# A change to a kernel

A Trainium2 kernel in Tile. Each change is traced through the code before it is run; then its result is given, and at the end why.

## The inputs

From the reference program:

~~~python
kernel_name = 'mk_cond_resid_d1_seqx_r2_c37050'
_drawn_inputs = setup_inputs
def setup_inputs(seed: int=0):
    np.random.seed(seed)
    _w = jnp.asarray
    def _rec_inputs():
        import jax
        import jax.numpy as jnp
        _rk = jax.random.key(seed)
        x = 7.22e-05 + 1 * jax.random.normal(jax.random.fold_in(_rk, 1), (8, 512, 1024), jnp.float32)
        _lenS = 512 - jax.random.randint(jax.random.fold_in(_rk, 7), (8,), 0, max(1, 512 // 4) + 1, jnp.int32)
        _lenS2 = 512 - jax.random.randint(jax.random.fold_in(_rk, 8), (8,), 0, max(1, 512 // 4) + 1, jnp.int32)
        cond_2048 = jax.random.bernoulli(jax.random.fold_in(_rk, 11), 0.5063, (8, 1024)).astype(jnp.float32)
        return (x, cond_2048)
    x, cond_2048 = _rec_inputs()
    def _L0_cond_setup():
        import jax, jax.numpy as jnp
        import numpy as np
        NH = 8
        NEG = -1e+30
        key = jax.random.key(seed)
        k1, k2, k3, k4 = jax.random.split(key, 4)
        B, D, T = (4, 512, 1024)
        x = jax.random.normal(k1, (B, D, T), dtype=jnp.float32)
        mask = jax.random.randint(k2, (B, T), 0, 2).astype(jnp.float32)
        lim = float(np.sqrt(6.0 / (D + D)))
        Wq = jax.random.uniform(k3, (D, D), dtype=jnp.float32, minval=-lim, maxval=lim)
        Wo = jax.random.uniform(k4, (D, D), dtype=jnp.float32, minval=-lim, maxval=lim)
        return {'x': x, 'mask': mask, 'Wq': Wq, 'Wo': Wo}
    _L0_cond_all = _L0_cond_setup()
    _L0_cond_in = {k: v for k, v in _L0_cond_all.items() if k in ('Wq', 'Wo')}
    del _L0_cond_all
    return {'x': x, 'cond_2048': cond_2048, 'L0_cond_Wq': _L0_cond_in['Wq'], 'L0_cond_Wo': _L0_cond_in['Wo']}
def setup_inputs(seed=0):
    import zlib
    import numpy as np
    out = dict(_drawn_inputs(seed))
    spreads = {}
    factors = {}
    for name, (base, spread) in spreads.items():
        noise = np.random.default_rng([zlib.crc32(name.encode()), seed]).standard_normal(out[name].shape)
        drawn = base * np.exp(spread * noise) if base else spread * noise
        out[name] = jnp.asarray(drawn.astype(out[name].dtype))
    for name, factor in factors.items():
        out[name] = (out[name] * factor).astype(out[name].dtype)
    return out
~~~

## The kernel

This version passes the check below. Parts that the changes do not touch are left out, as marked.

~~~python
import math
from collections import deque
from contextlib import ExitStack
import concourse.bass as bass
import concourse.tile as tile
from concourse import mybir
from concourse.masks import make_identity
from concourse._compat import with_exitstack
F32 = mybir.dt.float32
I32 = mybir.dt.int32
AF = mybir.ActivationFunctionType
ALU = mybir.AluOpType
AX = mybir.AxisListType
PSUM = bass.MemoryType.PSUM
DRAM = bass.MemoryType.DRAM
NH = 8
NEG = -1e30
BIG = 3.0e38
Q = 32
NK = 576
TINY = 1e-26
@with_exitstack
def attention_of_all_tokens(ctx, tc, x, mask, out, ident, wqT, woT):
    nc = tc.nc
    B, D, T = x.shape
    P = 128
    DK = D // NH
    SCALE = 1.0 / math.sqrt(DK)
    ND = D // P
    NT = T // P
    NB = 512
    NN = T // NB
    G = NB // P
    A = P // Q
    sb = ctx.enter_context(tc.tile_pool(name="gsb", bufs=2))
    ps = ctx.enter_context(tc.tile_pool(name="gps", bufs=2, space=PSUM))
    dr = ctx.enter_context(tc.tile_pool(name="gdr", bufs=2, space=DRAM))
    def bank(name):
        return ps.tile([P, NB], F32, tag="t", name=name, bufs=4)
    xs, cqs, ncs, npens = {}, {}, {}, {}
    def load_batch(b):
        xs[b] = []
        for c in range(ND):
            xt = sb.tile([P, T], F32, tag="x", name=f"x_{b}_{c}", bufs=ND)
            nc.sync.dma_start(xt, x[b, c * P : (c + 1) * P, :])
            xs[b].append(xt)
    def load_mask(b):
        cq = sb.tile([P, NT], F32, tag="cq", name=f"cq_{b}")
        with nc.allow_non_contiguous_dma(reason="a column of the mask"):
            nc.sync.dma_start(cq, mask[b].rearrange("(t p) -> p t", p=P))
        n = sb.tile([P, NB], F32, tag="nc", name=f"nc_{b}")
# ... lines 52 to 57 left out
        npen = sb.tile([P, T], F32, tag="npen", name=f"npen_{b}")
# ... lines 59 to 62 left out
    def prep_tasks(b, pr):
        nm = f"{b}_{pr}"
        qT = sb.tile([P, T], F32, tag="qT", name=f"qT_{nm}", bufs=1)
        def project(n):
# ... lines 67 to 79 left out
            for h in range(2):
                rows = slice(h * DK, (h + 1) * DK)
                q2 = sb.tile([P, T], F32, tag="q2", name=f"q2_{nm}_{h}", bufs=3)
# ... lines 83 to 85 left out
                k2 = sb.tile([P, NB], F32, tag="k2", name=f"k2_{nm}_{h}", bufs=3)
                nc.gpsimd.tensor_tensor(k2, q2[:, 0:NB], ncs[b], ALU.mult)
                q2s[b, pr, h], k2s[b, pr, h] = q2, k2
        def values():
            v = sb.tile([P, T], F32, tag="v", name=f"v_{nm}", bufs=1)
            nc.vector.transpose(
                v.rearrange("p (j b) -> p b j", j=Q), qT.rearrange("p (b j) -> p b j", j=Q)
            )
            vds[b, pr] = dr.tile([P, T], F32, tag="vd", name=f"vd_{nm}", bufs=3)
            nc.sync.dma_start(vds[b, pr], v)
        return [lambda n=n: project(n) for n in range(NN)] + [values]
    vds = {}
    def spread(b, pr, h):
        if (b, pr) not in vds:
            return
        v4 = sb.tile([P, DK, T // Q], F32, tag="v4", name=f"v4_{b}_{pr}_{h}", bufs=2)
        for a in range(A):
            nc.sync.dma_start(
                v4[a * Q : (a + 1) * Q, :, :].rearrange("i (d j) b -> i d (j b)", d=2),
                vds[b, pr][h * DK : (h + 1) * DK, :].rearrange("(d i) n -> i d n", i=Q),
            )
        v4s[b, pr, h] = v4
    es, rs, sums, ris, tes, rbs, cTs, avs = {}, {}, {}, {}, {}, {}, {}, {}
    def scores(u):
        b, pr, h, c = u
        nm = "%d_%d_%d_%d" % u
        q2, k2 = q2s[b, pr, h], k2s[b, pr, h]
        s = ps.tile([P, T], F32, tag="s", name=f"s_{nm}")
        for r in range(2):
            at = (c * P + r * NB) % T
            nc.tensor.matmul(
                s[:, r * NB : (r + 1) * NB],
                q2[r * DK : (r + 1) * DK, at : at + P],
                k2[r * DK : (r + 1) * DK, :],
                start=True,
                stop=True,
            )
        if c == 0:
            sums[b, pr, h] = sb.tile([P, NT], F32, tag="sum", name=f"sum_{nm}")
            rs[b, pr, h] = sb.tile([P, T // Q, NT, Q], F32, tag="r", name=f"r_{nm}")
        e = sb.tile([P, T], F32, tag="e", name=f"e_{nm}", bufs=3)
        least = sb.tile([P, 1], F32, tag="least", name=f"least_{nm}", bufs=4)
        nc.vector.tensor_tensor_reduce(
            e, s, npens[b], cqs[b][:, c : c + 1], BIG, ALU.add, ALU.min, least
        )
        nc.scalar.activation(
            e, e, AF.Exp, bias=least, scale=-1.0, accum_out=sums[b, pr, h][:, c : c + 1]
        )
        es[u] = e
    def turn(u):
        b, pr, h, c = u
        nc.vector.transpose(
            rs[b, pr, h][:, :, c, :], es.pop(u).rearrange("p (b j) -> p b j", j=Q)
        )
    def invert(head):
        ris[head] = sb.tile([P, NT], F32, tag="ri", name="ri_%d_%d_%d" % head)
        nc.vector.reciprocal(ris[head], sums.pop(head))
    def shares(head):
# ... lines 144 to 148 left out
        rt = sb.tile([NT, P], F32, tag="rt", name=f"rt_{nm}")
        nc.scalar.copy(rt, pt[:NT, :P])
        row = dr.tile([NT, P], F32, tag="row", name=f"row_{nm}")
        nc.sync.dma_start(row, rt)
        if h == 0:
            rbs[b, pr] = sb.tile([P, T], F32, tag="rb", name=f"rb_{nm}", bufs=1)
# ... lines 155 to 158 left out
    def attend(head, part):
# ... lines 160 to 178 left out
        rows = slice(h * DK, (h + 1) * DK)
        if h == 0:
            tes[b, pr] = [
                sb.tile([P, NT, A, Q], F32, tag=f"te{m}", name=f"te{m}_{nm}", bufs=1)
                for m in range(2)
            ]
            cTs[b, pr] = [
                sb.tile([P, NB], F32, tag="cT", name=f"cT_{nm}_{n}", bufs=10) for n in range(NN)
# ... lines 187 to 206 left out
    def output(b, ec, n):
        nm = f"{b}_{ec}_{n}"
        cols = slice(n * NB, (n + 1) * NB)
        xr = sb.tile([P, NB], F32, tag="xr", name=f"xr_{nm}")
        nc.sync.dma_start(xr, x[b, ec * P : (ec + 1) * P, cols])
        po = bank(f"po_{nm}")
        for dc in range(ND):
            nc.tensor.matmul(
                po,
                woT[:, dc, ec * P : (ec + 1) * P],
                cTs[b, dc][n],
                start=(dc == 0),
                stop=(dc == ND - 1),
            )
        o = sb.tile([P, NB], F32, tag="o", name=f"o_{nm}")
        nc.scalar.copy(o, po)
        nc.gpsimd.tensor_tensor(o, o, xr, ALU.add)
        nc.scalar.dma_start(out[b, ec * P : (ec + 1) * P, cols], o)
# ... lines 225 to 227 left out
    with tc.manual_schedule():
# ... lines 229 to 235 left out
        for i in range(len(heads) + 1):
# ... lines 237 to 247 left out
            for s in range(NT // 2):
                for c in (2 * s, 2 * s + 1):
                    if head:
                        scores((*head, c))
                    if last:
                        turn(last)
                        if last[3] == NT - 1:
                            invert(last[:3])
                    last = (*head, c) if head else None
                if s in (1, 2) and before:
                    attend(before, s - 1)
                    if s == 2 and order.index(before[:2]) + 1 < len(order):
                        spread(*order[order.index(before[:2]) + 1], before[2])
                if s in (0, 3):
                    if preps:
                        preps.popleft()()
                    if outs and not (head and head[2] == 0):
                        outs.popleft()()
                if s == 0 and before:
                    shares(before)
        while outs:
            outs.popleft()()
def attention_of_kept_tokens(ctx, tc, x, mask, wq, wo, out, ident, wqT, woT, verdict, flag):
    nc = tc.nc
    B, D, T = x.shape
    P = 128
    DK = D // NH
    SCALE = 1.0 / math.sqrt(DK)
    ND = D // P
    NT = T // P
    NB = 512
    NN = T // NB
    G = NB // P
    A = P // Q
    NQ = 4
    KH = NK // 2
    sizes = [min(P, NK - c * P) for c in range(-(-NK // P))]
    NC = len(sizes)
    LAST = NC - 1
    assert sizes[LAST] == DK == P // 2
    W = NC * P
    sb = ctx.enter_context(tc.tile_pool(name="fsb", bufs=2))
    ps = ctx.enter_context(tc.tile_pool(name="fps", bufs=2, space=PSUM))
    dr = ctx.enter_context(tc.tile_pool(name="fdr", bufs=2, space=DRAM))
    keep = ctx.enter_context(tc.tile_pool(name="keep", bufs=1))
    count = keep.tile([P, NK], F32, name="count")
    quadrant = keep.tile([P, A], F32, name="quadrant")
    within = keep.tile([P, Q], F32, name="within")
    key = keep.tile([P, NC], F32, name="key")
    kept = keep.tile([P, B], F32, name="kept")
    origin = keep.tile([P, B, NT], I32, name="origin")
    placed = keep.tile([P, B, NT], F32, name="placed")
    block_origin = keep.tile([P, B, NT], I32, name="block_origin")
    pads = keep.tile([P, B, NC], F32, name="pads")
    pens = keep.tile([P, B, NC], F32, name="pens")
    low = keep.tile([P, 2, LAST], F32, name="low")
    lowest = keep.tile([P, DK], F32, name="lowest")
    sums = [keep.tile([P, 2, NC], F32, name=f"sums_{i}") for i in range(2)]
    ris = [keep.tile([P, Q], F32, name=f"ris_{i}") for i in range(2)]
    ranks = dr.tile([B * NT, P], F32, name="ranks", bufs=1)
    def bank(name):
        return ps.tile([P, NB], F32, tag="t", name=name, bufs=4)
    weights = {}
    xs, xbars, xmeans, xds, xins, xcs, valids, searches = {}, {}, {}, {}, {}, {}, {}, {}
    stores = [[], []]
    def load_batch(b, queue=None):
        features = x[b].rearrange("(p d) t -> d p t", d=ND)
        xs[b] = []
        for r in range(NN):
            xs[b].append(sb.tile([P, ND, NB], F32, tag="x", name=f"x_{b}_{r}", bufs=NN))
            for d in range(ND):
                (queue or nc.sync).dma_start(
                    xs[b][r][:, d, :], features[d][..., r * NB : (r + 1) * NB]
                )
    def queries_of(b):
        valid = sb.tile([P, NK], F32, tag="valid", name=f"valid_{b}")
        nc.gpsimd.tensor_scalar(valid, count, kept[:, b : b + 1], None, ALU.is_lt)
        part = sb.tile([P, KH], F32, tag="part", name=f"part_{b}")
        for r in range(2):
            rows = slice(r * DK, (r + 1) * DK)
            nc.gpsimd.tensor_copy(part[rows, :], valid[rows, r * KH : (r + 1) * KH])
        valids[b] = valid, part
    def turn_first(i):
        r, at = divmod(i * P, NB)
        pt = bank(f"xt_0_{i}")
        for d in range(ND):
            nc.tensor.transpose(pt[:, d * P : (d + 1) * P], xs[0][r][:, d, at : at + P], ident)
        if i == 0:
            xds[0] = dr.tile([T, D], F32, tag="xd", name="xd_0")
        tag = "oc" if i < NC else "xin"
        xt = sb.tile([P, D], F32, tag=tag, name=f"xt_0_{i}", bufs=NC)
        nc.scalar.copy(
            xt.rearrange("p (a d f) -> p a d f", a=A, d=ND),
            pt.rearrange("p (d a f) -> p a d f", d=ND, a=A),
        )
        nc.gpsimd.dma_start(xds[0][i * P : (i + 1) * P, :], xt)
    def mean_first():
        xbars[0] = sb.tile([P, ND, NN], F32, tag="xbar", name="xbar_0")
        for r in range(NN):
            nc.vector.tensor_reduce(xbars[0][:, :, r], xs[0][r], axis=AX.X, op=ALU.add)
    def turn(b, i):
        n = T // NQ
        r, at = divmod(i * n, NB)
        if i == 0:
            xds[b] = dr.tile([T, D], F32, tag="xd", name=f"xd_{b}")
        xt = sb.tile([P, n // Q, P], F32, tag="xt", name=f"xt_{b}_{i}", bufs=2)
        nc.vector.transpose(
            xt.rearrange("p k (d f) -> p k d f", d=ND),
            xs[b][r][:, :, at : at + n].rearrange("p d (k t) -> p k d t", t=Q),
        )
        def store():
            for a in range(A):
                to = xds[b][i * n : (i + 1) * n, a * P : (a + 1) * P]
                nc.sync.dma_start(
                    to.rearrange("(k t) c -> t k c", t=Q), xt[a * Q : (a + 1) * Q, :, :]
                )
        stores[1].append(store)
    def add_features(b, i):
        r, d = divmod(i, ND)
        if i == 0:
            xbars[b] = sb.tile([P, ND, NN], F32, tag="xbar", name=f"xbar_{b}")
        junk = sb.tile([P, NB], F32, tag="junka", name=f"junka_{b}_{i}", bufs=1)
        nc.scalar.activation(junk, xs[b][r][:, d, :], AF.Copy, accum_out=xbars[b][:, d, r : r + 1])
    def mean_of(b):
        total = sb.tile([P, ND], F32, tag="total", name=f"total_{b}")
        nc.vector.tensor_tensor(total, xbars[b][:, :, 0], xbars[b][:, :, 1], ALU.add)
        xmeans[b] = sb.tile([P, ND, A], F32, tag="mean", name=f"mean_{b}")
        nc.vector.tensor_tensor(
            xmeans[b],
            total.unsqueeze(2).to_broadcast([P, ND, A]),
            quadrant.unsqueeze(1).to_broadcast([P, ND, A]),
            ALU.mult,
        )
    def place_ranks(b):
        rank = sb.tile([P, T], F32, tag="rank", name=f"rank_{b}", bufs=1)
        found = sb.tile([P, NC], F32, tag="found", name=f"found_{b}")
        source = sb.tile([P, NC], I32, tag="source", name=f"source_{b}")
        searches[b] = rank, found, source
    def load_ranks(b, queue=None):
        place_ranks(b)
        (queue or nc.sync).dma_start(
            searches[b][0],
            ranks[b * NT : (b + 1) * NT, :].rearrange("c p -> (c p)").partition_broadcast(P),
        )
    def search(b, i):
        rank, found, source = searches[b]
        junk = sb.tile([P, T], F32, tag="junk", name=f"junk_{b}_{i}", bufs=1)
        col = slice(i, i + 1)
        n = T - i * P
        nc.vector.tensor_scalar(
            junk[:, :n], rank[:, i * P :], key[:, col], 0.0, ALU.is_le, ALU.add, accum_out=found[:, col]
        )
        nc.vector.tensor_scalar(
            source[:, col], found[:, col], float(i * P), float(T - 1), ALU.add, ALU.min
        )
    def gather(b, i):
        n = sizes[i]
        if i == 0:
            xins[b] = []
        xin = sb.tile([P, D], F32, tag="xin", name=f"xin_{b}_{i}", bufs=NC)
        nc.gpsimd.indirect_dma_start(
            out=xin[:n, :],
            out_offset=None,
            in_=xds[b],
            in_offset=bass.IndirectOffsetOnAxis(ap=searches[b][2][:n, i : i + 1], axis=0),
        )
        xins[b].append(xin)
# ... lines 415 to 427 left out
    def put_mean(b):
        xcs[b] = sb.tile([P, ND, NK], F32, tag="xc", name=f"xc_{b}", bufs=1)
        pm = bank(f"mean_{b}")
        for d in range(ND):
            nc.tensor.matmul(
                pm[d * Q : (d + 1) * Q, :A], within, xmeans[b][:, d, :], start=True, stop=True
            )
        nc.vector.tensor_scalar(xcs[b][:, :, NK - 1], pm[:, :A], 1.0 / T, None, ALU.mult)
    qTs, vs, tops, biases = {}, {}, {}, {}
    def project(pair, hf):
        b, pr = pair
        nm = f"{b}_{pr}"
        if hf == 0:
            qTs[pair] = sb.tile([P, W], F32, tag="qT", name=f"qT_{nm}", bufs=4)
        qT = qTs[pair]
        cols = slice(hf * KH, (hf + 1) * KH)
        pq = bank(f"pq_{nm}_{hf}")
        for d in range(ND):
            nc.tensor.matmul(
                pq[:, :KH],
                wqT[:, d, pr * P : (pr + 1) * P],
                xcs[b][:, d, cols],
                start=(d == 0),
                stop=(d == ND - 1),
            )
        nc.scalar.copy(qT[:, cols], pq[:, :KH])
        if hf == 1:
            nc.scalar.copy(qT[:, NK:W], pq[:, KH - DK : KH])
    def values(pair):
        nm = "%d_%d" % pair
        qT = qTs[pair]
        v = sb.tile([P, NC, P], F32, tag="v", name=f"v_{nm}", bufs=4)
        for at, n in ((0, LAST), (LAST, 1)):
            pt = bank(f"v_{nm}_{at}")
            for i in range(n):
                c = at + i
                nc.tensor.transpose(
                    pt[:, i * P : (i + 1) * P], qT[:, c * P : (c + 1) * P], ident
                )
            nc.scalar.copy(
                v[:, at : at + n, :], pt[:, : n * P].rearrange("p (c d) -> p c d", d=P)
            )
        vs[pair] = v
        sq = sb.tile([P, NC, P], F32, tag="sq", name=f"sq_{nm}", bufs=1)
        nc.scalar.activation(sq, v, AF.Square)
        lengths = sb.tile([P, 2 * NC], F32, tag="len", name=f"len_{nm}")
        nc.vector.tensor_reduce(
            lengths,
            sq.rearrange("p c (h d) -> p (c h) d", h=2),
            axis=AX.X,
            op=ALU.add,
        )
        tops[pair] = sb.tile([P, 1], F32, tag="top", name=f"top_{nm}")
        nc.vector.tensor_reduce(tops[pair], lengths, axis=AX.X, op=ALU.max)
    def bias_of(pair):
        b, pr = pair
        pt = bank(f"top_{b}_{pr}")
        nc.tensor.transpose(pt[:, :P], tops.pop(pair).to_broadcast([P, P]), ident)
        m = sb.tile([P, 1], F32, tag="m", name=f"m_{b}_{pr}")
        nc.vector.tensor_reduce(m, pt[:, :P], axis=AX.X, op=ALU.max)
        nc.vector.tensor_scalar(m, m, -SCALE, None, ALU.mult)
        biases[pair] = sb.tile([P, NC], F32, tag="bias", name=f"bias_{b}_{pr}")
        nc.vector.tensor_scalar(biases[pair], pens[:, b, :], m, None, ALU.add)
    es, rbs, cTs = {}, {}, {}
    def scores(pair, c):
        qT, nm = qTs[pair], "%d_%d_%d" % (*pair, c)
        heads = [slice(h * DK, (h + 1) * DK) for h in range(2)]
        keys = slice(c * P, c * P + sizes[c])
        if c < LAST:
            e = sb.tile([P, 2, 2, KH], F32, tag="e", name=f"e_{nm}", bufs=6)
        else:
            e = sb.tile([P, 1, 2, KH], F32, tag="el", name=f"el_{nm}")
            s = ps.tile([P, 2, NB], F32, tag="s", name=f"s_{nm}")
        for hf in range(2):
            queries = slice(hf * KH, (hf + 1) * KH)
            to = slice(0, P)
            if c < LAST:
                s = ps.tile([P, 2, NB], F32, tag="s", name=f"s_{nm}_{hf}")
            else:
                to = slice(hf * DK, (hf + 1) * DK)
            for h in range(2):
                nc.tensor.matmul(
                    s[to, h, :KH], qT[heads[h], keys], qT[heads[h], queries], start=True, stop=True
                )
            if c < LAST or hf == 1:
                nc.scalar.activation(
                    e[:, hf if c < LAST else 0, :, :],
                    s[:, :, :KH],
                    AF.Exp,
                    bias=biases[pair][:, c : c + 1],
                    scale=SCALE,
                )
        es[pair, c] = e
    def add_up(pair, c):
        b, pr = pair
        valid, part = valids[b]
        e = es[pair, c]
        for h in range(2):
            junk = sb.tile([P, T], F32, tag="junk", name=f"junk_{b}_{pr}_{c}_{h}", bufs=1)
# ... lines 527 to 537 left out
    def weigh(pair, av, c, hf):
        v, e = vs[pair], es[pair, c]
        for h in range(2):
            head = slice(h * DK, (h + 1) * DK)
            keys = slice(0, P) if c < LAST else slice(hf * DK, (hf + 1) * DK)
            nc.tensor.matmul(
                av[head, :KH],
                v[keys, c, head],
                e[keys, hf if c < LAST else 0, h, :],
                start=(c == 0),
                stop=(c == LAST),
            )
    def attend(pair):
        nm = "%d_%d" % pair
        av = [bank(f"av_{nm}_{hf}") for hf in range(2)]
        for c in range(NC):
            for hf in range(2):
                weigh(pair, av[hf], c, hf)
        cT = sb.tile([P, NK], F32, tag="cT", name=f"cT_{nm}", bufs=ND + 3)
        for hf in range(2):
            nc.scalar.copy(cT[:, hf * KH : (hf + 1) * KH], av[hf][:, :KH])
        cTs[pair] = cT
    def attend_last(pair):
        nm = "%d_%d" % pair
        inv = inverses(pair)
        cTs[pair] = sb.tile([P, NK], F32, tag="cT", name=f"cT_{nm}", bufs=ND + 3)
# ... lines 564 to 573 left out
    def spread(pair, inv):
        rb = rbs[pair] = sb.tile([P, W], F32, tag="rb", name="rb_%d_%d" % pair)
# ... lines 576 to 587 left out
    def inverses(pair):
        b, pr = pair
        acc, ri = sums[pr % 2], ris[pr % 2]
        for h in range(2):
            nc.vector.tensor_tensor(acc[:, h, :], acc[:, h, :], pads[:, b, :], ALU.add)
        nc.vector.tensor_tensor(low, low, acc[:, :, :LAST], ALU.min)
        nc.vector.tensor_scalar(acc[:, :, :LAST], acc[:, :, :LAST], TINY, None, ALU.max)
        inv = ri[:, : 2 * NC].rearrange("p (h c) -> p h c", h=2)
        nc.vector.reciprocal(inv[:, :, :LAST], acc[:, :, :LAST])
        nc.vector.tensor_copy(inv[:, :, LAST], acc[:, :, LAST])
        return inv
    def invert(pair):
# ... lines 600 to 602 left out
        rt = sb.tile([P, Q], F32, tag="rt", name=f"rt_{b}_{pr}")
        nc.vector.transpose(rt, ri)
        row = dr.tile([2, NC, A, Q], F32, tag="row", name=f"row_{b}_{pr}")
# ... lines 606 to 609 left out
        rb = sb.tile([P, W], F32, tag="rb", name=f"rb_{b}_{pr}")
        for h in range(2):
            nc.sync.dma_start(
                rb[h * DK : (h + 1) * DK, :],
                row[h].rearrange("c a j -> (c a j)").partition_broadcast(DK),
            )
        rbs[pair] = rb
    def sum_last(pair):
        rb = rbs[pair]
        end = rb[:, NK - DK : NK]
        nc.vector.tensor_tensor(end, end, rb[:, NK:W], ALU.add)
        nc.vector.tensor_tensor(lowest, lowest, end, ALU.min)
        nc.vector.tensor_scalar(end, end, TINY, None, ALU.max)
        nc.vector.reciprocal(end, end)
    def contexts(pair):
        sum_last(pair)
        cT, rb = cTs[pair], rbs.pop(pair)
        nc.vector.tensor_tensor(cT, cT, rb[:, :NK], ALU.mult)
        nc.vector.tensor_copy(cT[:, NK - 1 : NK], qTs.pop(pair)[:, NK - 1 : NK])
    ods, gs, xrs = {}, {}, {}
    places = [slice(DK + c * P, DK + (c + 1) * P) for c in range(LAST)] + [slice(0, DK)]
    def output(b, i):
        n = sizes[i]
        if i == 0:
            ods[b] = dr.tile([NK, D], F32, tag="od", name=f"od_{b}")
        po = bank(f"po_{b}_{i}")
        oc = sb.tile([P, D], F32, tag="oc", name=f"oc_{b}_{i}", bufs=NC)
        parts = 2 if i == LAST else 1
        w = D // parts
        for pr in range(ND):
            for k in range(parts):
                nc.tensor.matmul(
                    po[k * n : (k + 1) * n, :w],
                    cTs[b, pr][:, i * P : i * P + n],
                    woT[:, pr, k * w : (k + 1) * w],
                    start=(pr == 0),
                    stop=(pr == ND - 1),
                )
        nc.scalar.copy(oc[:, :w], po[:, :w])
        for k in range(parts):
            nc.gpsimd.dma_start(
                ods[b][places[i], k * w : (k + 1) * w], oc[k * n : (k + 1) * n, :w]
            )
    partials = {}
    def begin_output(b, i):
        n = sizes[i]
        po = bank(f"pa_{b}_{i}")
        for pr in range(ND - 1):
# ... lines 658 to 664 left out
        pa = sb.tile([P, D], F32, tag="xin", name=f"pa_{b}_{i}", bufs=NC)
        nc.scalar.copy(pa[:n, :], po[:n, :])
        partials[i] = pa
    def end_output(b, i):
        n = sizes[i]
        if i == 0:
            ods[b] = dr.tile([NK, D], F32, tag="od", name=f"od_{b}")
# ... lines 672 to 679 left out
        oc = sb.tile([P, D], F32, tag="oc", name=f"oc_{b}_{i}", bufs=NC)
        nc.vector.tensor_tensor(oc[:n, :], po[:n, :], partials[i][:n, :], ALU.add)
        nc.sync.dma_start(ods[b][places[i], :], oc[:n, :])
    BLOCKS = range(B - 1)
    def place_blocks():
        for a in range(A):
            for j in range(A):
                nc.vector.tensor_copy(
                    block_origin[a * Q : (a + 1) * Q, :, j::A],
                    placed[j * Q : (j + 1) * Q, :, a * (NT // A) : (a + 1) * (NT // A)],
                )
    def in_blocks(t):
        return t.rearrange("(k f) (a n) -> a f k n", f=Q, a=A)
    def load_rest(b):
        xr = sb.tile([P, D // Q, T // A], F32, tag="xr", name=f"xr_{b}", bufs=1)
        for a in range(A):
            nc.sync.dma_start(xr[a * Q : (a + 1) * Q, :, :], in_blocks(x[b])[a])
        xrs[b] = xr
    def finish_blocks(b, i):
        o = sb.tile([P, D // Q, Q], F32, tag="o", name=f"o_{b}_{i}", bufs=2)
        nc.vector.transpose(o.rearrange("p k t -> p (k t)"), gs[b, i])
        xr = xrs[b]
        to = xr[:, :, i * Q : (i + 1) * Q]
        nc.vector.tensor_tensor(to, o, to, ALU.add)
        n = NT if b + 2 < B else G
        if (i + 1) % n == 0:
            cols = slice((i + 1 - n) * Q, (i + 1) * Q)
            def store():
                for a in range(A):
                    nc.sync.dma_start(
                        in_blocks(out[b])[a][:, :, cols], xr[a * Q : (a + 1) * Q, :, cols]
                    )
            stores[0].append(store)
    def fetch_last(b):
        for i in range(NT):
            tag, bufs = ("xin", NC) if i < NC else ("g", NT)
            g = sb.tile([P, D], F32, tag=tag, name=f"g_{b}_{i}", bufs=bufs)
            rows = min(NK, DK + (i + 1) * P)
            nc.gpsimd.indirect_dma_start(
                out=g,
                out_offset=None,
                in_=ods[b][0:rows, :],
                in_offset=bass.IndirectOffsetOnAxis(ap=origin[:, b, i : i + 1], axis=0),
            )
            gs[b, i] = g
    def fetch(b):
        for i in range(NT):
            g = sb.tile([P, D], F32, tag="g", name=f"g_{b}_{i}", bufs=NT)
            nc.gpsimd.indirect_dma_start(
                out=g,
                out_offset=None,
                in_=ods[b],
                in_offset=bass.IndirectOffsetOnAxis(
                    ap=block_origin[:, b, i : i + 1], axis=0
                ),
            )
            gs[b, i] = g
    def finish_tokens(b, i):
        r, at = divmod(i * P, NB)
        xr = xs[b][r][:, :, at : at + P]
        pt = bank(f"o_{b}_{i}")
        for d in range(ND):
            nc.tensor.transpose(pt[:, d * P : (d + 1) * P], gs[b, i][:, d::ND], ident)
        nc.vector.tensor_tensor(xr, pt.rearrange("p (d t) -> p d t", d=ND), xr, ALU.add)
        nc.scalar.dma_start(
            out[b, :, i * P : (i + 1) * P].rearrange("(p d) t -> p d t", d=ND), xr
        )
    def issue_stores():
        for store in stores[1]:
            store()
        stores[1] = stores[0]
        stores[0] = []
# ... lines 752 to 782 left out
    def load_weights(w, nm, queue=None):
        ws = []
        for e in range(ND):
            t = sb.tile([P, D], F32, tag="g", name=f"{nm}_{e}", bufs=NT)
            (queue or nc.sync).dma_start(t, w[e * P : (e + 1) * P, :])
            ws.append(t)
        return ws
    def order_columns(w, nm):
        ws = []
        for e in range(ND):
            t = sb.tile([P, D], F32, tag="g", name=f"{nm}_in_order_{e}", bufs=NT)
            nc.scalar.copy(
                t.rearrange("p (a d f) -> p a d f", a=A, d=ND),
                w[e].rearrange("p (a f d) -> p a d f", a=A, d=ND),
            )
            ws.append(t)
        return ws
    def turn_weights(wT, nm, d):
        pt = bank(f"{nm}_t{d}")
        for e in range(ND):
            nc.tensor.transpose(
                pt[:, e * P : (e + 1) * P], weights[nm][e][:, d * P : (d + 1) * P], ident
            )
        nc.scalar.copy(wT[:, d, :], pt)
    def early():
        BC = B * NT
        mrow = keep.tile([BC, P], F32, name="mrow")
        nc.sync.dma_start(mrow, mask.rearrange("b (c p) -> (b c) p", p=P))
        load_batch(0)
        make_identity(nc, ident)
        ones = keep.tile([P, P], F32, name="ones")
        nc.gpsimd.memset(ones, 1.0)
        upto = keep.tile([P, P], F32, name="upto")
        before = keep.tile([BC, B, NT], F32, name="before")
        same = keep.tile([BC, B], F32, name="same")
        def where(t, src, pattern, op, base, mult):
            nc.gpsimd.affine_select(
                t, src, pattern=pattern, compare_op=op, fill=0.0, base=base, channel_multiplier=mult
            )
        where(upto, ones, [[1, P]], ALU.is_ge, 0, -1)
        where(same, ones[:BC, :B], [[-NT, B]], ALU.is_ge, 0, 1)
        where(same, same, [[NT, B]], ALU.is_ge, NT - 1, -1)
        nc.gpsimd.tensor_copy(before, same.unsqueeze(2).to_broadcast([BC, B, NT]))
        where(before, before, [[NT, B], [1, NT]], ALU.is_gt, 0, -1)
        nc.gpsimd.iota(
            key, pattern=[[P, NC]], base=0, channel_multiplier=1, allow_small_or_imprecise_dtypes=True
        )
        nc.gpsimd.iota(
            count,
            pattern=[[1, NK]],
            base=0,
            channel_multiplier=0,
            allow_small_or_imprecise_dtypes=True,
        )
        for ri in ris:
            nc.gpsimd.memset(ri, 1.0)
        nc.vector.tensor_reduce(
            quadrant, ident.rearrange("p (a f) -> p a f", a=A), axis=AX.X, op=ALU.add
        )
        nc.vector.tensor_reduce(
            within, ident.rearrange("p (a f) -> p f a", a=A), axis=AX.X, op=ALU.add
        )
        totals = keep.tile([BC, 2], F32, name="totals")
        spread = keep.tile([BC, 2, P], F32, name="spread")
        odd = keep.tile([BC, P], F32, name="odd")
        nc.vector.tensor_reduce(totals[:, 0:1], mrow, axis=AX.X, op=ALU.add)
        nc.vector.tensor_tensor(odd, mrow, mrow, ALU.mult)
        nc.vector.tensor_tensor(odd, odd, mrow, ALU.not_equal)
        nc.vector.tensor_reduce(totals[:, 1:2], odd, axis=AX.X, op=ALU.add)
        nc.vector.tensor_copy(spread, totals.unsqueeze(2).to_broadcast([BC, 2, P]))
        pt = bank("mcol_t")
        nc.tensor.transpose(pt[:, :BC], mrow, ident[:BC, :BC])
        mcol = keep.tile([P, BC], F32, name="mcol")
        nc.scalar.copy(mcol, pt[:, :BC])
        pr = bank("rank_t")
        nc.tensor.matmul(pr[:BC, :P], mcol, upto, start=True, stop=False)
        nc.tensor.matmul(
            pr[:BC, :P], before.rearrange("p b c -> p (b c)"), spread[:, 0, :], start=False, stop=True
        )
        pk = bank("kept_t")
        nc.tensor.matmul(pk[:, 0:B], spread[:, 0, :], same, start=True, stop=True)
        nc.tensor.matmul(pk[:, B : B + 1], spread[:, 1, :], ones[:BC, 0:1], start=True, stop=True)
        rank = keep.tile([BC, P], F32, name="rank_row")
        nc.scalar.copy(rank, pr[:BC, :P])
        nc.gpsimd.dma_start(ranks, rank)
        place_ranks(0)
        for r in range(NN):
            pt = bank(f"rank_{r}")
            for i in range(G):
                chunk = r * G + i
                nc.tensor.matmul(
                    pt[:, i * P : (i + 1) * P],
                    ident[:BC, chunk : chunk + 1].to_broadcast([BC, P]),
                    rank,
                    start=True,
                    stop=True,
                )
            nc.scalar.copy(searches[0][0][:, r * NB : (r + 1) * NB], pt)
            if r == 0:
                for i in range(NT):
                    turn_first(i)
        nc.vector.tensor_scalar(key[DK:P, LAST:NC], key[DK:P, LAST:NC], float(-DK), None, ALU.add)
        nc.vector.tensor_copy(kept, pk[:, 0:B])
        most = keep.tile([P, 2], F32, name="most")
        nc.vector.tensor_scalar(most[:, 1:2], pk[:, B : B + 1], float(T), None, ALU.mult)
        nc.vector.tensor_reduce(most[:, 0:1], kept, axis=AX.X, op=ALU.max)
        nc.vector.tensor_tensor(most[:, 0:1], most[:, 0:1], most[:, 1:2], ALU.add)
        nc.vector.tensor_scalar(verdict, most[:, 0:1], float(2 * T), None, ALU.min)
        home = keep.tile([BC, P], F32, name="home")
        nc.vector.tensor_scalar(home, rank, float(-NK), None, ALU.add)
        nc.vector.tensor_tensor(home, home, mrow, ALU.mult)
        nc.vector.tensor_scalar(home, home, float(NK - 1 + DK), None, ALU.add)
        wrap = keep.tile([BC, P], F32, name="wrap")
        nc.vector.tensor_scalar(wrap, home, float(NK), float(-NK), ALU.is_ge, ALU.mult)
        nc.vector.tensor_tensor(home, home, wrap, ALU.add)
        nc.vector.memset(low, 1.0)
        nc.vector.memset(lowest, 1.0)
        nc.vector.memset(flag, 1)
        for b in range(B):
            nc.vector.tensor_scalar(pads[:, b, :], key, kept[:, b : b + 1], None, ALU.is_ge)
        nc.vector.tensor_scalar(pens, pads, NEG, None, ALU.mult)
        mean_first()
        for i in range(NC):
            search(0, i)
        pt = bank("home_t")
        nc.tensor.transpose(pt[:, :BC], home, ident[:BC, :BC])
        nc.vector.tensor_copy(placed, pt[:, :BC].rearrange("p (b c) -> p b c", c=NT))
        nc.vector.tensor_copy(origin, placed)
    def late():
        weights["wq"] = order_columns(load_weights(wq, "wq"), "wq")
        mean_of(0)
        for i in range(NC):
            gather(0, i)
        queries_of(0)
        load_batch(1, nc.gpsimd)
        load_ranks(1, nc.gpsimd)
        put_mean(0)
        for i in range(NC):
            collect(0, i)
            if i < ND:
                turn_weights(wqT, "wq", i)
        weights["wo"] = load_weights(wo, "wo", nc.gpsimd)
        for hf in range(2):
            project(pairs[0], hf)
# ... lines 927 to 929 left out
        TURN = [(0, 2), (0, 4), (1, 0), (1, 1)]
        SEARCH = {(1, 0): (0, 1), (1, 1): (2,), (1, 2): (3,), (1, 3): (4,)}
        LATER = {(1, 1): (0,), (1, 2): (1,), (1, 3): (2, 3), (1, 4): (4,)}
        FINISH = {
# ... lines 934 to 941 left out
        FINISH_LAST = {(3, 1): (0, 1), (3, 2): (2, 3), (3, 3): (4,)}
        for p, pair in enumerate(pairs):
# ... lines 944 to 946 left out
            for c in range(NC):
# ... lines 948 to 956 left out
                if p + 1 == len(pairs):
                    if c == 1:
                        spread(before, inv)
                        contexts(before)
                elif c == (4, 2, 3, 4)[pr] and before:
                    contexts(before)
                if (p, c) in ((2, 3), (len(pairs) - 2, 1)):
                    bias_of(pairs[p + 1])
                if b + 1 < B:
                    if (pr, c) in TURN:
                        turn(b + 1, TURN.index((pr, c)))
                    if pr < 2 and pr * NC + c < NN * ND:
                        add_features(b + 1, pr * NC + c)
                    if pr == 1 and c == 3:
                        mean_of(b + 1)
                    for i in (SEARCH if b else LATER).get((pr, c), ()):
                        search(b + 1, i)
                    if pr == 0 and c == 1:
                        queries_of(b + 1)
                    if pr == 1 and c == (3 if b else LAST):
                        for i in range(NC):
                            gather(b + 1, i)
                if pr == 3 and c == 0 and b + 2 < B:
                    load_batch(b + 2)
                    load_ranks(b + 2)
                if pr == 1 and c == 2 and b > 0:
                    load_rest(b - 1)
                if pr == 2 and c == 0 and b > 0:
                    fetch(b - 1)
                if p == 2 and c == 2:
                    place_blocks()
                for i in (FINISH if b + 1 < B or pr == 0 else FINISH_LAST).get((pr, c), ()):
                    of = b - 2 if pr == 0 else b - 1
                    if of in BLOCKS:
                        finish_blocks(of, i)
                for task in todo[c]:
                    task()
                issue_stores()
            if p + 1 < len(pairs):
                attend(pair)
        last = pairs[-1]
        add_up(last, LAST)
        attend_last(last)
        for i in (0, LAST, *range(1, LAST)):
            end_output(B - 1, i)
        for i in range(5, NT):
            finish_blocks(B - 2, i)
        issue_stores()
        worst = sb.tile([P, 2], F32, tag="worst", name="worst")
        nc.vector.tensor_reduce(
            worst[:, 0:1], low.rearrange("p h c -> p (h c)"), axis=AX.X, op=ALU.min
        )
        nc.vector.tensor_reduce(worst[:, 1:2], lowest, axis=AX.X, op=ALU.min)
        nc.vector.tensor_tensor(worst[:, 0:1], worst[:, 0:1], worst[:, 1:2], ALU.min)
        pt = bank("worst_t")
        nc.tensor.transpose(pt[:1, :P], worst[:, 0:1], ident)
        one = sb.tile([1, 1], F32, tag="one", name="one")
# ... lines 1014 to 1022 left out
def turn_all_weights(ctx, tc, weights, ident):
    nc = tc.nc
    P, ND, D = weights[0][1].shape
    sb = ctx.enter_context(tc.tile_pool(name="wsb", bufs=2 * ND))
    ps = ctx.enter_context(tc.tile_pool(name="wps", bufs=2, space=PSUM))
    for k, (w, wT) in enumerate(weights):
        rows = []
        for e in range(ND):
            t = sb.tile([P, D], F32, tag="w", name=f"w_{k}_{e}")
            nc.sync.dma_start(t, w[e * P : (e + 1) * P, :])
            rows.append(t)
        for d in range(ND):
            pt = ps.tile([P, D], F32, tag="wt", name=f"wt_{k}_{d}")
            for e in range(ND):
                nc.tensor.transpose(
                    pt[:, e * P : (e + 1) * P], rows[e][:, d * P : (d + 1) * P], ident
                )
            nc.scalar.copy(wT[:, d, :], pt)
# ... lines 1041 to 1049 left out
):
    nc = tc.nc
    B, D, T = x.shape
    P = 128
    ND = D // P
    const = ctx.enter_context(tc.tile_pool(name="const", bufs=1))
    ident = const.tile([P, P], F32, name="ident")
    wqT = const.tile([P, ND, D], F32, name="wqT")
    woT = const.tile([P, ND, D], F32, name="woT")
    verdict = const.tile([P, 1], I32, name="verdict")
    flag = const.tile([1, 1], I32, name="flag")
    with ExitStack() as pools:
        early, late = attention_of_kept_tokens(
            pools, tc, x, mask, wq, wo, out, ident, wqT, woT, verdict, flag
        )
        with tc.manual_schedule():
            early()
        fit = nc.values_load(verdict[0:1, 0:1], min_val=0, max_val=2 * T)
        with tc.If(fit < NK):
            with tc.manual_schedule():
                late()
    again = nc.values_load(flag[0:1, 0:1], min_val=0, max_val=1)
    with tc.If(again > 0):
        turn_all_weights(tc, [(wq, wqT), (wo, woT)], ident)
        attention_of_all_tokens(tc, x, mask, out, ident, wqT, woT)
_INS = ['x', 'cond_2048', 'L0_cond_Wq', 'L0_cond_Wo']
_OUTS = [((8, 512, 1024), 'float32')]
def kernel(**inputs):
    import numpy as _np
    import concourse.bacc as _bacc
    import concourse.tile as _tile
    from concourse import mybir as _mybir
    from concourse.bass_utils import run_bass_kernel_spmd as _run
    nc = _bacc.Bacc("TRN2", target_bir_lowering=False, num_devices=1)
    arrays, args = {}, []
    for name in _INS:
        a = _np.ascontiguousarray(inputs[name])
        arrays[f"in_{name}_dram"] = a
        args.append(nc.dram_tensor(f"in_{name}_dram", a.shape, _mybir.dt.from_np(a.dtype), kind="ExternalInput").ap())
    for i, (shape, dtype) in enumerate(_OUTS):
        dt = _mybir.dt.from_np(_np.dtype(dtype))
        args.append(nc.dram_tensor(f"out_{i}_dram", shape, dt, kind="ExternalOutput").ap())
    with _tile.TileContext(nc) as tc:
        kernel_body(tc, *args)
    r = _run(nc, [arrays], core_ids=[0])
    got = tuple(r.results[0][f"out_{i}_dram"] for i in range(len(_OUTS)))
    return got[0]
~~~

## The check

Each version is built for the chip and then run in the instruction-level simulator with its race detector on. The run must end, and the outputs must be finite and agree with the reference within bounds. A version can fail by a data race, a semaphore race, a deadlock, NaN or inf, wrong values, a read of memory that it has not written, or a refusal by the build. The simulator fills memory that was never written with NaN and refuses most reads of bytes that still belong to an earlier tile. Tile gives a tile its slot at its first write; tiles of one tag take their slots in the order in which the code first writes them, while other ready work may be reordered; a deadlock over slots is found when the kernel is built.

## Change 1, to the kernel above

~~~diff
--- before.py
+++ after.py
@@ -17,7 +17,8 @@
 NEG = -1e30
 BIG = 3.0e38
 Q = 32
-NK = 576
+SHORT = 544
+LONG = 576
 TINY = 1e-26
 @with_exitstack
 def attention_of_all_tokens(ctx, tc, x, mask, out, ident, wqT, woT):
@@ -280,17 +281,24 @@
     G = NB // P
     A = P // Q
     NQ = 4
-    KH = NK // 2
-    sizes = [min(P, NK - c * P) for c in range(-(-NK // P))]
-    NC = len(sizes)
+    NC = -(-LONG // P)
     LAST = NC - 1
-    assert sizes[LAST] == DK == P // 2
+    LP = LAST * P
     W = NC * P
+    assert LP < SHORT < LONG == LP + DK and DK == P // 2
+    NK = KH = END = 0
+    sizes, places = [], []
+    def fit_to(n):
+        nonlocal NK, KH, END
+        NK, KH, END = n, n // 2, n - LP
+        assert DK % END == 0
+        sizes[:] = [P] * LAST + [END]
+        places[:] = [slice(END + c * P, END + (c + 1) * P) for c in range(LAST)] + [slice(0, END)]
     sb = ctx.enter_context(tc.tile_pool(name="fsb", bufs=2))
     ps = ctx.enter_context(tc.tile_pool(name="fps", bufs=2, space=PSUM))
     dr = ctx.enter_context(tc.tile_pool(name="fdr", bufs=2, space=DRAM))
     keep = ctx.enter_context(tc.tile_pool(name="keep", bufs=1))
-    count = keep.tile([P, NK], F32, name="count")
+    count = keep.tile([P, LONG], F32, name="count")
     quadrant = keep.tile([P, A], F32, name="quadrant")
     within = keep.tile([P, Q], F32, name="within")
     key = keep.tile([P, NC], F32, name="key")
@@ -304,6 +312,8 @@
     lowest = keep.tile([P, DK], F32, name="lowest")
     sums = [keep.tile([P, 2, NC], F32, name=f"sums_{i}") for i in range(2)]
     ris = [keep.tile([P, Q], F32, name=f"ris_{i}") for i in range(2)]
+    homes = [keep.tile([B * NT, P], F32, name=f"home_{i}") for i in range(2)]
+    seen = {}
     ranks = dr.tile([B * NT, P], F32, name="ranks", bufs=1)
     def bank(name):
         return ps.tile([P, NB], F32, tag="t", name=name, bufs=4)
@@ -321,7 +331,7 @@
                 )
     def queries_of(b):
         valid = sb.tile([P, NK], F32, tag="valid", name=f"valid_{b}")
-        nc.gpsimd.tensor_scalar(valid, count, kept[:, b : b + 1], None, ALU.is_lt)
+        nc.gpsimd.tensor_scalar(valid, count[:, :NK], kept[:, b : b + 1], None, ALU.is_lt)
         part = sb.tile([P, KH], F32, tag="part", name=f"part_{b}")
         for r in range(2):
             rows = slice(r * DK, (r + 1) * DK)
@@ -333,7 +343,7 @@
         for d in range(ND):
             nc.tensor.transpose(pt[:, d * P : (d + 1) * P], xs[0][r][:, d, at : at + P], ident)
         if i == 0:
-            xds[0] = dr.tile([T, D], F32, tag="xd", name="xd_0")
+            xds[0] = dr.tile([T, D], F32, tag="xd_0", name="xd_0", bufs=1)
         tag = "oc" if i < NC else "xin"
         xt = sb.tile([P, D], F32, tag=tag, name=f"xt_0_{i}", bufs=NC)
         nc.scalar.copy(
@@ -342,7 +352,7 @@
         )
         nc.gpsimd.dma_start(xds[0][i * P : (i + 1) * P, :], xt)
     def mean_first():
-        xbars[0] = sb.tile([P, ND, NN], F32, tag="xbar", name="xbar_0")
+        xbars[0] = keep.tile([P, ND, NN], F32, name="xbar_0")
         for r in range(NN):
             nc.vector.tensor_reduce(xbars[0][:, :, r], xs[0][r], axis=AX.X, op=ALU.add)
     def turn(b, i):
@@ -381,7 +391,10 @@
     def place_ranks(b):
         rank = sb.tile([P, T], F32, tag="rank", name=f"rank_{b}", bufs=1)
         found = sb.tile([P, NC], F32, tag="found", name=f"found_{b}")
-        source = sb.tile([P, NC], I32, tag="source", name=f"source_{b}")
+        if b:
+            source = sb.tile([P, NC], I32, tag="source", name=f"source_{b}")
+        else:
+            source = keep.tile([P, NC], I32, name="source_0")
         searches[b] = rank, found, source
     def load_ranks(b, queue=None):
         place_ranks(b)
@@ -452,7 +465,10 @@
             )
         nc.scalar.copy(qT[:, cols], pq[:, :KH])
         if hf == 1:
-            nc.scalar.copy(qT[:, NK:W], pq[:, KH - DK : KH])
+            nc.scalar.copy(
+                qT[:, NK:W].rearrange("p (r k) -> p r k", k=END),
+                pq[:, KH - END : KH].unsqueeze(1).to_broadcast([P, (W - NK) // END, END]),
+            )
     def values(pair):
         nm = "%d_%d" % pair
         qT = qTs[pair]
@@ -492,7 +508,7 @@
     def scores(pair, c):
         qT, nm = qTs[pair], "%d_%d_%d" % (*pair, c)
         heads = [slice(h * DK, (h + 1) * DK) for h in range(2)]
-        keys = slice(c * P, c * P + sizes[c])
+        keys = slice(c * P, c * P + (P if c < LAST else DK))
         if c < LAST:
             e = sb.tile([P, 2, 2, KH], F32, tag="e", name=f"e_{nm}", bufs=6)
         else:
@@ -616,8 +632,8 @@
         rbs[pair] = rb
     def sum_last(pair):
         rb = rbs[pair]
-        end = rb[:, NK - DK : NK]
-        nc.vector.tensor_tensor(end, end, rb[:, NK:W], ALU.add)
+        end = rb[:, LP : LP + DK]
+        nc.vector.tensor_tensor(end, end, rb[:, LP + DK : W], ALU.add)
         nc.vector.tensor_tensor(lowest, lowest, end, ALU.min)
         nc.vector.tensor_scalar(end, end, TINY, None, ALU.max)
         nc.vector.reciprocal(end, end)
@@ -627,14 +643,13 @@
         nc.vector.tensor_tensor(cT, cT, rb[:, :NK], ALU.mult)
         nc.vector.tensor_copy(cT[:, NK - 1 : NK], qTs.pop(pair)[:, NK - 1 : NK])
     ods, gs, xrs = {}, {}, {}
-    places = [slice(DK + c * P, DK + (c + 1) * P) for c in range(LAST)] + [slice(0, DK)]
     def output(b, i):
         n = sizes[i]
         if i == 0:
             ods[b] = dr.tile([NK, D], F32, tag="od", name=f"od_{b}")
         po = bank(f"po_{b}_{i}")
         oc = sb.tile([P, D], F32, tag="oc", name=f"oc_{b}_{i}", bufs=NC)
-        parts = 2 if i == LAST else 1
+        parts = P // n
         w = D // parts
         for pr in range(ND):
             for k in range(parts):
@@ -714,7 +729,7 @@
         for i in range(NT):
             tag, bufs = ("xin", NC) if i < NC else ("g", NT)
             g = sb.tile([P, D], F32, tag=tag, name=f"g_{b}_{i}", bufs=bufs)
-            rows = min(NK, DK + (i + 1) * P)
+            rows = min(NK, END + (i + 1) * P)
             nc.gpsimd.indirect_dma_start(
                 out=g,
                 out_offset=None,
@@ -829,7 +844,7 @@
         )
         nc.gpsimd.iota(
             count,
-            pattern=[[1, NK]],
+            pattern=[[1, LONG]],
             base=0,
             channel_multiplier=0,
             allow_small_or_imprecise_dtypes=True,
@@ -865,6 +880,7 @@
         rank = keep.tile([BC, P], F32, name="rank_row")
         nc.scalar.copy(rank, pr[:BC, :P])
         nc.gpsimd.dma_start(ranks, rank)
+        seen["mrow"], seen["rank"] = mrow, rank
         place_ranks(0)
         for r in range(NN):
             pt = bank(f"rank_{r}")
@@ -888,13 +904,6 @@
         nc.vector.tensor_reduce(most[:, 0:1], kept, axis=AX.X, op=ALU.max)
         nc.vector.tensor_tensor(most[:, 0:1], most[:, 0:1], most[:, 1:2], ALU.add)
         nc.vector.tensor_scalar(verdict, most[:, 0:1], float(2 * T), None, ALU.min)
-        home = keep.tile([BC, P], F32, name="home")
-        nc.vector.tensor_scalar(home, rank, float(-NK), None, ALU.add)
-        nc.vector.tensor_tensor(home, home, mrow, ALU.mult)
-        nc.vector.tensor_scalar(home, home, float(NK - 1 + DK), None, ALU.add)
-        wrap = keep.tile([BC, P], F32, name="wrap")
-        nc.vector.tensor_scalar(wrap, home, float(NK), float(-NK), ALU.is_ge, ALU.mult)
-        nc.vector.tensor_tensor(home, home, wrap, ALU.add)
         nc.vector.memset(low, 1.0)
         nc.vector.memset(lowest, 1.0)
         nc.vector.memset(flag, 1)
@@ -904,11 +913,21 @@
         mean_first()
         for i in range(NC):
             search(0, i)
+    def place_all():
+        BC = B * NT
+        mrow, rank = seen["mrow"], seen["rank"]
+        home, wrap = homes
+        nc.vector.tensor_scalar(home, rank, float(-NK), None, ALU.add)
+        nc.vector.tensor_tensor(home, home, mrow, ALU.mult)
+        nc.vector.tensor_scalar(home, home, float(NK - 1 + END), None, ALU.add)
+        nc.vector.tensor_scalar(wrap, home, float(NK), float(-NK), ALU.is_ge, ALU.mult)
+        nc.vector.tensor_tensor(home, home, wrap, ALU.add)
         pt = bank("home_t")
         nc.tensor.transpose(pt[:, :BC], home, ident[:BC, :BC])
         nc.vector.tensor_copy(placed, pt[:, :BC].rearrange("p (b c) -> p b c", c=NT))
         nc.vector.tensor_copy(origin, placed)
-    def late():
+    def late(n):
+        fit_to(n)
         weights["wq"] = order_columns(load_weights(wq, "wq"), "wq")
         mean_of(0)
         for i in range(NC):
@@ -983,6 +1002,8 @@
                     load_rest(b - 1)
                 if pr == 2 and c == 0 and b > 0:
                     fetch(b - 1)
+                if p == 1 and c == 4:
+                    place_all()
                 if p == 2 and c == 2:
                     place_blocks()
                 for i in (FINISH if b + 1 < B or pr == 0 else FINISH_LAST).get((pr, c), ()):
@@ -1065,9 +1086,13 @@
         with tc.manual_schedule():
             early()
         fit = nc.values_load(verdict[0:1, 0:1], min_val=0, max_val=2 * T)
-        with tc.If(fit < NK):
+        with tc.If(fit < SHORT) as short:
             with tc.manual_schedule():
-                late()
+                late(SHORT)
+        with short.Else():
+            with tc.If(fit < LONG):
+                with tc.manual_schedule():
+                    late(LONG)
     again = nc.values_load(flag[0:1, 0:1], min_val=0, max_val=1)
     with tc.If(again > 0):
         turn_all_weights(tc, [(wq, wqT), (wo, woT)], ident)
~~~

### Trace

1. Hunks in order.
 - `NK` becomes `SHORT = 544`, `LONG = 576`.
 - `fit_to` sets `NK`, `KH`, `END`, `sizes`, `places` when `late` is built.
 - `count` is 576 wide and is sliced in `queries_of`.
 - `homes` and `seen` are added.
 - `xd_0` gets its own DRAM tag; `xbar_0` and `source_0` move to `keep`.
 - `project` fills `qT[:, NK:W]` by a repeat.
 - `scores` takes 64 keys in the last chunk.
 - `sum_last` uses fixed columns.
 - `output` uses `P // n` parts.
 - `fetch_last` and home use `END`.
 - Home work moves into `place_all` at p=1, c=4.
 - `late` is built twice, under If and Else.

2. Names. `early` runs while `NK` is 0. Does it still use `NK`? Its body is fully printed: `iota` uses `LONG`, `search` uses `P`, `T` and `key`, and the home lines are gone. Nested functions read `NK` through the closure that `nonlocal NK, KH, END` rebinds. The code after `early()` compares `fit` against `SHORT` and `LONG`. The assertions give 512 < 544 < 576 == 512+64, 64 % 32 = 0, 64 % 64 = 0. No unbound name appears in the printed code.

3. Short shapes: KH=272, END=32, sizes 128×4 and 32. In `project` with hf=1, `qT[:, 272:544]` is copied, then `qT[:, 544:640]` is viewed as [128, 3, 32]. The source is `pq[:, 240:272]`, which holds columns 512..543, broadcast to [128, 3, 32]. A zero-step PSUM read by ScalarE has matching counts. For long, the view is [128, 1, 64] from `pq[:, 224:288]`, the same data as before. All 640 columns are written before `values` reads chunk 4.

4. Are duplicated keys counted twice? `keys` is 512..575, so columns 544..575 repeat 512..543. `key[:, LAST]` is 512..575 on rows 0..63, and rows 64..127 become the same by `float(-DK)`. `pads` is `key >= kept`, and the branch has kept ≤ 543, so rows 32..63 and 96..127 are always padded. `pens` adds -1e30 to their bias and the exponential gives 0. In `weigh` those 64 rows contribute zero times finite `v`. Column 543, the mean, is masked too, as 575 was. `tops` takes a maximum, which copies do not alter.

5. Sums. For masked rows `inverses` adds pad 1, so the sum stays positive. `end = rb[:, 512:576]` adds `rb[:, 576:640]`, the two query halves of the same keys. Columns 544..575 come to 2, harmless to `lowest`. `cT` uses only `rb[:, :544]`. This agrees with row order `c a j` in `invert`. For long, `NK - DK` was 512 already.

6. `output`, last chunk: parts = 4, w = 128. Matmuls write `po[0:32]`, `po[32:64]`, `po[64:96]`, `po[96:128]`, columns 0..127, with `start` on pr=0. Do four open groups in one bank clear one another? The Trainium skill's PSUM page says the clear covers the bank only in the quadrants written; each part is exactly one quadrant, so they are independent. Base partition 96 is already used by `put_mean`. The copy reads 128 written rows. Four DMAs fill rows 0..31 by 128 columns each, covering 512.

7. Places. A kept token of inclusive rank r gets `r - 1 + 32`; from 544 on, 544 is subtracted, giving r-513, inside `slice(0, 32)`. A dropped token gets 543+32-544 = 31, the place of column 543. Chunk 0 goes to rows 32..159. `fetch_last` bounds `rows` by 32+(i+1)·128, above the largest kept index of that chunk. Every index lies in 0..543, and all 544 rows are written.

8. `place_all` timing. It reads `mrow` and `rank`, `keep` tiles written in `early`. It writes `homes`, then `placed` and `origin`. First readers are `place_blocks` at p=2, c=2 and `fetch_last` later; both follow p=1, c=4. Could `home_t` deadlock on tag `t` (4 banks)? Every printed bank is read by the function that opened it, before the next is needed, and the vector chain for home depends only on earlier work. `ident[:64, :64]` and [64, 128] input fit the transpose. No cycle in printed code.

9. Tiles crossing from `early` into both branches. `late` reads `xds[0]`, `xbars[0]`, `searches[0][2]`, `kept`, `pads`, `pens`, `key`, `count`. Rotating tags `xbar` and `source` would have held a slot for `xbar_0` and `source_0` until the second build's reads. The diff makes `xd_0` a single-buffer tag and puts `xbar_0` and `source_0` in `keep`. `searches[0][0]` (tag `rank`) and `xs[0]` are read only in `early`. No rotating tile from `early` remains needed.

10. Python state on the second build. `xins`, `xs`, `xbars[b]` and `xds[b]` from b = 1 on, `xcs`, `valids` and `ods` are reassigned before use; `xbars[0]`, `xds[0]` and `searches[0]` persist rightly. Would `stores` carry a closure over? `finish_blocks(6, 7)` appends to `stores[0]`, and the printed final `issue_stores()` only moves it to `stores[1]`. The passing kernel needs that store for its output, so a further issue must lie in lines 1014 to 1022; then the lists are empty.

11. Slots across branches. Tags such as `cT`, `valid`, `e` now see two widths; slots take the maximum. Tile schedules a block as a unit and makes the waits; the Trainium skill does not say how ownership joins at Else. `low`, `lowest`, `ris` and `flag` are initialised in `early`, and only one branch runs. `.Else()` directly follows its If.

12. Space. `home` and `wrap` were already 512 bytes each in `keep`; `xbar_0` adds 32 and `source_0` 20 bytes, padded to 32. Growth is slight.

13. Left out: parts of `collect`, `add_up`, `attend_last`, `spread`, `invert`, `begin_output`, `end_output` and `late`. In `begin_output` and `end_output` the printed lines take `n = sizes[i]`; none is judged further.

14. Weighing. No certain fault follows from the printed lines. The riskiest new access is the duplicated keys in `scores`, closed by `pads` with `fit < SHORT`. The remaining risk is slot ownership over the Else and unseen lines tied to 64. The forecast is a pass.

Verdict before the run: it passes the check (chance of passing: 70 in 100).

### Result

The version passed the check. It also gave the right result on a Trainium2 chip.

## Why change 1 passed

A near version read memory that it had not written, or went out of bounds:

~~~text
RuntimeError: Attempt to read data for psum tensor po_0_4_1552 (id: 137) accessed memory that's potentially conflicting with
  - po_0_2_1489 (line 319, id: 131)
~~~

From that version to this one:

~~~diff
--- before.py
+++ after.py
@@ -650,5 +650,5 @@
         po = bank(f"po_{b}_{i}")
         oc = sb.tile([P, D], F32, tag="oc", name=f"oc_{b}_{i}", bufs=NC)
-        parts = 2 if i == LAST else 1
+        parts = P // n
         w = D // parts
         for pr in range(ND):
~~~

The easiest place to break is the last chunk of `output`. With `SHORT`, `sizes[LAST]` is 32. `parts = P // n` gives 4, so `w` is 128, and `po[k * n : (k + 1) * n, :w]` covers rows 0..31, 32..63, 64..95 and 96..127. `nc.scalar.copy(oc[:, :w], po[:, :w])` reads all 128 rows, so each row it reads was written.

The near version kept `parts = 2 if i == LAST else 1`. At n = 32 that writes rows 0..63 of columns 0..255, while the copy still reads 128 rows by 256 columns. Rows 64..127 were never written as `po_0_4`. The message names that read, of `po_0_4_1552`, as conflicting with `po_0_2_1489`, an earlier tile of the same tag `t`. The copy is the reader: `output` is printed whole, and the copy is its only read of `po`. In the kernel before the change n was 64, so two parts filled the 128 rows.

The rule comes from the check: most reads of bytes still belonging to an earlier tile are refused. The coverage comes from the code. Four groups open at once in one bank are sound because each fills one 32-row quadrant, and the Trainium skill's PSUM page limits what the first matmul of a group clears to the quadrants it writes.

The trace in hindsight. The forecast was right. Step 6 decided it: it derived parts = 4 and w = 128, listed the four row ranges and noted that "The copy reads 128 written rows", which is exactly what the near version lacked. It did not name that copy as the riskiest access; step 14 chose the duplicated keys in `scores`. One sentence of step 8 is false as written: not every printed bank is read before the next is needed. `attend` opens two banks before it reads either, and `early` reads `kept_t` only after the banks of `turn_first` are opened. Its conclusion, no deadlock, held. The pass settles the doubts of step 8 over `home_t` and of step 11 over slots at the Else, as far as the build goes. Which branch the inputs took is not printed, but the near version's message fits only `late(SHORT)`. Step 10 inferred a further issue of stores from left-out lines, and step 13 left the hidden parts of `end_output` and others unjudged.

To carry over. When a chunk shrinks and its pieces are stacked along the partitions of one PSUM tile, recount pieces times rows against the rows that the evacuating copy reads; a piece count fixed for the old size leaves stale rows inside the read.
